# A change to a kernel

A Trainium2 kernel in Tile for eight cores. Each change is traced through the code before it is run; then its result is given, and at the end why.

## The inputs

From the reference program:

~~~python
kernel_name = 'mk_adj_ffn_d1_adj_r2_6ab273'
~~~

The reference program's inputs, by name, type and shape, before any split over the cores:

~~~text
x: bfloat16 [1354, 256]
adj: bfloat16 [1354, 1354]
L0_gnn_Wq: bfloat16 [256, 256]
L0_gnn_bq: bfloat16 [256]
L0_gnn_Wk: bfloat16 [256, 256]
L0_gnn_bk: bfloat16 [256]
L0_gnn_Wv: bfloat16 [256, 256]
L0_gnn_bv: bfloat16 [256]
L0_ffn_router_w: bfloat16 [256, 8]
L0_ffn_w1: bfloat16 [8, 256, 1024]
L0_ffn_b1: bfloat16 [8, 1024]
L0_ffn_w2: bfloat16 [8, 1024, 256]
L0_ffn_b2: bfloat16 [8, 256]
L0_ffn_gamma: bfloat16 [8, 256]
L0_ffn_beta: bfloat16 [8, 256]
~~~

## The kernel

This version passes the check below.

~~~python
import concourse.bass as bass
from concourse import mybir
AF = mybir.ActivationFunctionType
OP = mybir.AluOpType
AX = mybir.AxisListType
BF = mybir.dt.bfloat16
F32 = mybir.dt.float32
U32 = mybir.dt.uint32
ET = mybir.EngineType
N, D, F, E = 1354, 256, 1024, 8
NT = 11
TC = 170
HB = 85
C = 64
def input_shard_spec():
    return {}
def kernel(tc, ins, outs):
    nc = tc.nc
    with tc.sbuf_pool(name="sb", bufs=1) as sb, tc.psum_pool(name="ps", bufs=1) as ps:
        with tc.manual_schedule(engines={ET.PE, ET.DVE, ET.Activation, ET.Pool, ET.SP}):
            res = body(tc, nc, ins, sb, ps)
        gather(tc, nc, sb, res, outs[0])
def gather(tc, nc, sb, res, out):
    every = sb.tile([HB, 8, 2 * D], BF, name="every", tag="every")
    with tc.collective(replica_groups=[list(range(8))], shared_outs=[every[:]], sems=1) as cc:
        (recv,) = cc.sems
        inc = cc.remote_dma_broadcast_einops(every[:], res[:].rearrange("p h d -> p (h d)"), remote_sem=recv,
                                             repeat="R p f -> S p R f")
        cc.wait_inc(recv, inc, acquire=[every[:]])
    nc.sync.dma_start(out=out[:7 * TC, :].rearrange("(r h p) d -> p r h d", h=2, p=HB),
                      in_=every[:, :7, :].rearrange("p r (h d) -> p r h d", h=2))
    dup = 8 * TC - N
    nc.scalar.dma_start(out=out[7 * TC:N - HB, :], in_=every[dup:, 7, :D])
    nc.scalar.dma_start(out=out[N - HB:, :], in_=every[:, 7, D:])
def body(tc, nc, ins, sb, ps):
    V, S, G, T = nc.vector, nc.scalar, nc.gpsimd, nc.tensor
    def st(shape, dt=F32, name=None, bufs=1):
        return sb.tile(shape, dt, name=name, tag=name, bufs=bufs)
    nbuf = {"A": 2, "B": 4, "C": 1, "D": 1}
    def pt(tag, dt=F32):
        w = 512 if dt == F32 else 1024
        return ps.tile([128, w], dt, name="ps_" + tag + ("f" if dt == F32 else "h"), tag=tag, bufs=nbuf[tag])
    x_sb = st([128, NT, D], BF, "x_sb")
    adj = st([HB, 2, NT * 128], BF, "adj")
    xo = st([HB, 2, D], BF, "xo")
    wq = st([128, 2, D], BF, "wq")
    wk = st([128, 2, D], BF, "wk")
    wv = st([128, 2, D], BF, "wv")
    ones = st([128, 512], BF, "ones")
    V.memset(ones[:], 1.0)
    V.memset(x_sb[64:128, NT - 1, :], 0.0)
    idf = st([128, 128], F32, "idf")
    G.memset(idf[:], 0.0)
    G.affine_select(out=idf[:], in_=idf[:], compare_op=OP.not_equal, fill=1.0, base=0,
                    pattern=[[-1, 128]], channel_multiplier=1)
    G.memset(adj[:, :, N:], -1e30)
    def ldx(a, b):
        nc.sync.dma_start(out=x_sb[:, a:b, :], in_=ins["x"][a * 128:b * 128, :].rearrange("(t p) d -> p t d", p=128))
    ldx(0, 4)
    S.dma_start(out=wk[:], in_=ins["L0_gnn_Wk"].rearrange("(t p) d -> p t d", p=128))
    ldx(4, 8)
    S.dma_start(out=wq[:], in_=ins["L0_gnn_Wq"].rearrange("(t p) d -> p t d", p=128))
    pid = nc.sync.partition_id()
    start = nc.s_assert_within(pid * TC - (pid // 7) * (8 * TC - N), 0, N - TC,
                                skip_runtime_bounds_check_because="pid is in range(8)")
    nc.sync.dma_start(out=xo[:], in_=ins["x"][bass.ds(start, TC), :].rearrange("(h p) d -> p h d", p=HB))
    rw = st([128, 2, E], BF, "rw")
    S.dma_start(out=rw[:], in_=ins["L0_ffn_router_w"].rearrange("(t p) e -> p t e", p=128))
    ldx(8, 10)
    S.preload_act_table_set("natural_log_exp_and_others")
    nc.sync.dma_start(out=x_sb[:N - 1280, 10, :], in_=ins["x"][1280:N, :])
    nc.sync.dma_start(out=adj[:, :, :N], in_=ins["adj"][bass.ds(start, TC), :].rearrange("(h p) j -> p h j", p=HB))
    S.dma_start(out=wv[:], in_=ins["L0_gnn_Wv"].rearrange("(t p) d -> p t d", p=128))
    rows = st([64, 128], BF, "rows")
    S.dma_start(out=rows[:], in_=ins["L0_ffn_b1"].rearrange("e (t p) -> (e t) p", p=128))
    w1, w2 = [], []
    for e in range(E):
        w1.append(st([128, 2, F], BF, f"w1_{e}"))
        w2.append(st([128, 8, D], BF, f"w2_{e}"))
        nc.sync.dma_start(out=w1[e][:], in_=ins["L0_ffn_w1"][e].rearrange("(t p) f -> p t f", p=128))
        nc.sync.dma_start(out=w2[e][:], in_=ins["L0_ffn_w2"][e].rearrange("(t p) d -> p t d", p=128))
    epa = st([128, 1], F32, "epa")
    V.memset(epa[:], 1e-5)
    epb = st([128, 1], F32, "epb")
    V.memset(epb[:], 1e-6)
    idb = st([128, 128], BF, "idb")
    V.tensor_copy(out=idb[:], in_=idf[:])
    id2 = st([HB, HB], BF, "id2")
    V.tensor_scalar(out=id2[:], in0=idf[:HB, :HB], scalar1=2.0, scalar2=None, op0=OP.mult)
    nid = st([HB, HB], F32, "nid")
    V.tensor_scalar(out=nid[:], in0=idf[:HB, :HB], scalar1=-1.0, scalar2=None, op0=OP.mult)
    bqc = st([128, 2], BF, "bqc")
    G.dma_start(out=bqc[:], in_=ins["L0_gnn_bq"].rearrange("(t p) -> p t", p=128))
    bvc = st([128, 2], BF, "bvc")
    G.dma_start(out=bvc[:], in_=ins["L0_gnn_bv"].rearrange("(t p) -> p t", p=128))
    bv = st([1, D], BF, "bv")
    G.dma_start(out=bv[:], in_=ins["L0_gnn_bv"].rearrange("(o d) -> o d", o=1))
    acc = pt("D")
    wb = [acc]
    def W(n, cols=512):
        for _ in range(n):
            T.matmul(out=wb[0][:, :cols], lhsT=ones[:, :128], rhs=ones[:, :cols], start=True, stop=True,
                     skip_group_check=True)
    def rstd(o, var, eps):
        S.activation(out=o, in_=var, func=AF.Ln, bias=eps)
        S.activation(out=o, in_=o, func=AF.Exp, scale=-0.5)
    class LN:
        def __init__(self, src, n, parts, name):
            self.src, self.n, self.parts = src, n, parts
            self.bs = st([parts, n, 6], F32, name + "_bs")
            self.mv = st([parts, n, 2], F32, name + "_mv")
            self.rs = st([parts, n], F32, name + "_rs")
            self.nm = st([parts, n], F32, name + "_nm")
        def stat(self, *idx):
            for i in idx:
                V.bn_stats(out=self.bs[:, i, :], in_=self.src[:, i, :])
        def aggr(self):
            for i in range(self.n):
                V.bn_aggr(out=self.mv[:, i, :], in_=self.bs[:, i, :])
        def stats(self):
            self.stat(*range(self.n))
            self.aggr()
        def rstd(self):
            rstd(self.rs[:], self.mv[:, :, 1], epa[:self.parts, :])
        def nmr(self):
            G.tensor_tensor(out=self.nm[:], in0=self.mv[:, :, 0], in1=self.rs[:], op=OP.mult)
            G.tensor_scalar(out=self.nm[:], in0=self.nm[:], scalar1=-1.0, scalar2=None, op0=OP.mult)
        def norm(self, eng, out, i):
            if eng == "A":
                S.activation(out=out, in_=self.src[:, i, :], func=AF.Identity, bias=self.nm[:, i:i + 1],
                             scale=self.rs[:, i:i + 1])
            else:
                (V if eng == "V" else G).tensor_scalar(out=out, in0=self.src[:, i, :], scalar1=self.mv[:, i, 0:1],
                                                       scalar2=self.rs[:, i:i + 1], op0=OP.subtract, op1=OP.mult)
    xn = st([128, NT, D], BF, "xn")
    xnT = st([128, 2, NT * 128], BF, "xnT")
    lg0 = LN(x_sb[:, 0:4, :], 4, 128, "ln0")
    lg1 = LN(x_sb[:, 4:8, :], 4, 128, "ln1")
    lg2 = LN(x_sb[:, 8:11, :], 3, 128, "ln2")
    lgo = LN(xo, 2, HB, "lno")
    xno = st([HB, 2, D], BF, "xno")
    xnoT = st([128, 2, TC], BF, "xnoT")
    def norm(lg, a, i, eng):
        lg.norm(eng, xn[:, a + i, :], i)
    def tr(a, n):
        p = pt("A", BF)
        for i in range(n):
            for dt in range(2):
                T.transpose(out=p[:, dt * 512 + i * 128:dt * 512 + (i + 1) * 128],
                            in_=xn[:, a + i, dt * 128:(dt + 1) * 128], identity=idb[:])
        return p
    def ev(p, a, n, eng):
        o = xnT[:, :, a * 128:(a + n) * 128]
        i = p[:].rearrange("p (t j) -> p t j", t=2)[:, :, :n * 128]
        V.tensor_copy(out=o, in_=i) if eng == "V" else S.copy(out=o, in_=i)
    W(8)
    lg0.stats()
    lg1.stat(0, 1)
    lgo.stats()
    gm = st([128, 2, D], BF, "gm")
    pg = pt("C")
    for dt in range(2):
        for ot in range(2):
            T.matmul(out=pg[:, dt * D:(dt + 1) * D], lhsT=wq[:, ot, dt * 128:(dt + 1) * 128], rhs=wk[:, ot, :],
                     start=(ot == 0), stop=(ot == 1))
    pc = pt("B")
    for dt in range(2):
        T.matmul(out=pc[:, 0:E], lhsT=ones[:, :128], rhs=rw[:, dt, :], start=(dt == 0), stop=(dt == 1))
    T.matmul(out=pc[:, 64:128], lhsT=rows[:], rhs=idb[:64, :64], start=True, stop=True)
    for dt in range(2):
        for ot in range(2):
            T.matmul(out=pc[:, 16 + dt:17 + dt], lhsT=wk[:, ot, dt * 128:(dt + 1) * 128],
                     rhs=bqc[:, ot:ot + 1], start=(ot == 0), stop=(ot == 1))
    W(5)
    lg0.rstd()
    lg0.nmr()
    norm(lg0, 0, 3, "G")
    norm(lg0, 0, 0, "V")
    norm(lg0, 0, 2, "V")
    S.mul(out=gm[:], in_=pg[:].rearrange("p (t d) -> p t d", t=2), mul=1.0 / 16)
    norm(lg0, 0, 1, "A")
    lgo.rstd()
    bcol = st([128, 64], F32, "bcol")
    S.copy(out=bcol[:], in_=pc[:, 64:128])
    lg1.stat(2, 3)
    for h in range(2):
        lgo.norm("V", xno[:, h, :], h)
    lg1.aggr()
    rwc = st([128, 2, E], F32, "rwc")
    rwp = st([128, 2, 2, E], BF, "rwp")
    for dt in range(2):
        V.scalar_tensor_tensor(out=rwc[:, dt, :], in0=pc[:, 0:E], scalar=-1.0 / D, in1=rw[:, dt, :],
                               op0=OP.mult, op1=OP.add)
    kb = st([128, 2], F32, "kb")
    V.tensor_scalar(out=kb[:], in0=pc[:, 16:18], scalar1=1.0 / 16, scalar2=None, op0=OP.mult)
    p0 = tr(0, 2)
    ev(p0, 0, 2, "A")
    W(1, 256)
    p1 = tr(2, 2)
    ev(p1, 2, 2, "A")
    W(1)
    p = pt("C", BF)
    for h in range(2):
        for dt in range(2):
            T.transpose(out=p[:, dt * 256 + h * 86:dt * 256 + h * 86 + HB],
                        in_=xno[:, h, dt * 128:(dt + 1) * 128], identity=idb[:HB, :HB])
    for h in range(2):
        V.tensor_copy(out=xnoT[:, :, h * HB:(h + 1) * HB],
                      in_=p[:, :512].rearrange("p (t i) -> p t i", t=2)[:, :, h * 86:h * 86 + HB])
    G.tensor_copy(out=rwp[:, :, 0, :], in_=rwc[:])
    G.tensor_tensor(out=rwp[:, :, 1, :], in0=rwc[:], in1=rwp[:, :, 0, :], op=OP.subtract)
    lg1.rstd()
    lg1.nmr()
    W(2)
    tT = st([128, 2, TC], BF, "tT")
    ptt = [pt("C"), pt("B")]
    for dt2 in range(2):
        for dt in range(2):
            T.matmul(out=ptt[dt2][:, :TC], lhsT=gm[:, dt, dt2 * 128:(dt2 + 1) * 128],
                     rhs=xnoT[:, dt, :], start=(dt == 0), stop=(dt == 1))
    norm(lg1, 4, 2, "G")
    lg2.stat(0, 1)
    norm(lg1, 4, 1, "A")
    V.tensor_scalar(out=tT[:, 0, :], in0=ptt[0][:, :TC], scalar1=kb[:, 0:1], scalar2=None, op0=OP.add)
    S.activation(out=tT[:, 1, :], in_=ptt[1][:, :TC], func=AF.Identity, bias=kb[:, 1:2])
    norm(lg1, 4, 0, "V")
    lg2.stat(2)
    lg2.aggr()
    norm(lg1, 4, 3, "A")
    lg2.rstd()
    lg2.nmr()
    b1r = st([128, E, 128], BF, "b1r")
    G.memset(b1r[:], 0.0)
    G.dma_start(out=b1r[0:4, :, :], in_=ins["L0_ffn_b1"][:, :F // 2].rearrange("e (t p) -> t e p", p=128))
    gam = st([E, D], BF, "gam")
    G.dma_start(out=gam[:], in_=ins["L0_ffn_gamma"][:, :])
    rows2 = st([16, 128], BF, "rows2")
    G.dma_start(out=rows2[:], in_=ins["L0_ffn_b2"].rearrange("e (t p) -> (e t) p", p=128))
    bet = st([E, D], BF, "bet")
    G.dma_start(out=bet[:], in_=ins["L0_ffn_beta"][:, :])
    groups = [(0, 3), (3, 6), (6, 9), (9, 11)]
    sc = []
    mx4 = st([128, 4, TC], F32, "mx4")
    def sadj(b):
        t0, t1 = groups[b]
        p = pt("B")
        sc.append(p)
        for t in range(t0, t1):
            o = (t - t0) * TC
            for h in range(2):
                T.matmul(out=p[:, o + h * HB:o + (h + 1) * HB], lhsT=adj[:, h, t * 128:(t + 1) * 128], rhs=id2[:],
                         start=(t == t0 and h == 0), stop=False)
    def scores(b):
        t0, t1 = groups[b]
        for t in range(t0, t1):
            o = (t - t0) * TC
            for dt in range(2):
                T.matmul(out=sc[b][:, o:o + TC], lhsT=xnT[:, dt, t * 128:(t + 1) * 128], rhs=tT[:, dt, :],
                         start=False, stop=(t == t1 - 1 and dt == 1))
    def smax(b):
        t0, t1 = groups[b]
        V.tensor_reduce(out=mx4[:, b, :], in_=sc[b][:, :(t1 - t0) * TC].rearrange("p (t i) -> p i t", i=TC),
                        axis=AX.X, op=OP.max)
    def mmax(b, eng):
        eng.tensor_tensor(out=mx4[:, 0, :], in0=mx4[:, 0, :], in1=mx4[:, b, :], op=OP.max)
    for b in range(4):
        sadj(b)
    W(1)
    scores(0)
    p2 = tr(4, 2)
    ev(p2, 4, 2, "A")
    norm(lg2, 8, 0, "V")
    norm(lg2, 8, 2, "V")
    norm(lg2, 8, 1, "A")
    smax(0)
    W(1)
    p3 = tr(6, 2)
    ev(p3, 6, 2, "A")
    scores(1)
    p4 = tr(8, 2)
    ev(p4, 8, 2, "A")
    smax(1)
    mmax(1, V)
    p5 = tr(10, 1)
    ev(p5, 10, 1, "A")
    scores(2)
    smax(2)
    mmax(2, V)
    scores(3)
    smax(3)
    mmax(3, V)
    eq = st([128, 4, 128], BF, "eq")
    G.affine_select(out=eq[:], in_=ones[:, :].rearrange("p (q r) -> p q r", q=4), compare_op=OP.is_ge, fill=0.0,
                    base=0, pattern=[[128, 4], [1, 128]], channel_multiplier=-C)
    G.affine_select(out=eq[:], in_=eq[:], compare_op=OP.is_ge, fill=0.0, base=C - 1,
                    pattern=[[-128, 4], [-1, 128]], channel_multiplier=C)
    tri = st([HB, HB], BF, "tri")
    G.affine_select(out=tri[:], in_=ones[:HB, :HB], compare_op=OP.is_ge, fill=0.0, base=0,
                    pattern=[[1, HB]], channel_multiplier=-1)
    ioe = st([HB, E], F32, "ioe")
    G.iota(ioe[:], pattern=[[1, E]], base=0, channel_multiplier=0, allow_small_or_imprecise_dtypes=True)
    iot = st([HB, C, E], BF, "iot")
    G.iota(iot[:], pattern=[[1, C], [0, E]], base=1, channel_multiplier=0, allow_small_or_imprecise_dtypes=True)
    pw = pt("A", BF)
    for dt in range(2):
        for ot in range(2):
            T.transpose(out=pw[:, dt * D + ot * 128:dt * D + (ot + 1) * 128],
                        in_=wv[:, ot, dt * 128:(dt + 1) * 128], identity=idb[:])
    for dt in range(2):
        for h in range(2):
            T.transpose(out=pw[:, 512 + dt * 256 + h * 86:512 + dt * 256 + h * 86 + HB],
                        in_=xo[:, h, dt * 128:(dt + 1) * 128], identity=idb[:HB, :HB])
    xoT = st([128, 2, 172], BF, "xoT")
    S.copy(out=xoT[:], in_=pw[:, 512:].rearrange("p (t i) -> p t i", t=2)[:, :, :172])
    wvT = st([128, 2, D], BF, "wvT")
    S.copy(out=wvT[:], in_=pw[:, :2 * D].rearrange("p (t d) -> p t d", t=2))
    W(5)
    pm_ = pt("C")
    for h in range(2):
        T.transpose(out=pm_[:HB, h * 128:(h + 1) * 128], in_=mx4[:, 0, h * HB:(h + 1) * HB], identity=idf[:])
    mx = st([HB, 2], F32, "mx")
    V.tensor_reduce(out=mx[:], in_=pm_[:HB, :256].rearrange("p (h j) -> p h j", h=2), axis=AX.X, op=OP.max)
    nmd = st([HB, 2, HB], BF, "nmd")
    V.tensor_tensor(out=nmd[:], in0=nid[:].unsqueeze(1).to_broadcast([HB, 2, HB]),
                    in1=mx[:].unsqueeze(2).to_broadcast([HB, 2, HB]), op=OP.mult)
    pv = pt("A")
    for dt in range(2):
        for ot in range(2):
            for k in range(2):
                T.matmul(out=pv[:, dt * E:(dt + 1) * E], lhsT=wv[:, ot, dt * 128:(dt + 1) * 128],
                         rhs=rwp[:, ot, k, :], start=(ot == 0 and k == 0), stop=(ot == 1 and k == 1),
                         skip_group_check=True)
    W(1)
    wvr = st([128, 2, 2, E], BF, "wvr")
    wvp = pv[:, :2 * E].rearrange("p (t e) -> p t e", t=2)
    V.tensor_copy(out=wvr[:, :, 0, :], in_=wvp)
    V.tensor_tensor(out=wvr[:, :, 1, :], in0=wvp, in1=wvr[:, :, 0, :], op=OP.subtract)
    P = st([128, NT, TC], BF, "P")
    for b, (t0, t1) in enumerate(groups):
        n = t1 - t0
        T.matmul(out=sc[b][:, :n * TC], lhsT=ones[:HB, :128],
                 rhs=nmd[:].rearrange("p h i -> p (h i)").unsqueeze(1).to_broadcast([HB, n, TC]),
                 start=False, stop=True, skip_group_check=True)
        S.activation(out=P[:, t0:t1, :], in_=sc[b][:, :n * TC].rearrange("p (t i) -> p t i", i=TC), func=AF.Exp)
    for h in range(2):
        T.matmul(out=acc[:HB, h * D:(h + 1) * D], lhsT=ones[0:1, :HB], rhs=bv[:], start=(h == 0), stop=False,
                 skip_group_check=True)
        T.matmul(out=acc[:HB, h * D:(h + 1) * D], lhsT=idb[:HB, :HB], rhs=xo[:, h, :], start=False, stop=False,
                 skip_group_check=True)
    pu = [pt("A"), pt("A")]
    prs = pt("C")
    def uacc(b):
        for t in range(*groups[b]):
            for dt in range(2):
                T.matmul(out=pu[dt][:, :TC], lhsT=xn[:, t, dt * 128:(dt + 1) * 128], rhs=P[:, t, :],
                         start=(t == 0), stop=(t == NT - 1))
            T.matmul(out=prs[:, :TC], lhsT=ones[:, :128], rhs=P[:, t, :], start=(t == 0), stop=(t == NT - 1))
    uacc(0)
    pl = pt("B")
    for h in range(2):
        for dt in range(2):
            for k in range(2):
                o = pl[:HB, h * E:(h + 1) * E]
                T.matmul(out=o, lhsT=xoT[:, dt, h * 86:h * 86 + HB], rhs=rwp[:, dt, k, :],
                         start=(h == 0 and dt == 0 and k == 0), stop=False, skip_group_check=True)
                T.matmul(out=o, lhsT=bvc[:, dt:dt + 1].to_broadcast([128, HB]), rhs=rwp[:, dt, k, :],
                         start=False, stop=False, skip_group_check=True)
    uacc(1)
    uacc(2)
    uacc(3)
    wb[0] = pt("B")
    uT = st([128, 2, TC], BF, "uT")
    rsi = st([128, TC], F32, "rsi")
    V.reciprocal(out=rsi[:], in_=prs[:, :TC])
    for dt in range(2):
        V.tensor_tensor(out=uT[:, dt, :], in0=pu[dt][:, :TC], in1=rsi[:], op=OP.mult)
    W(2)
    for h in range(2):
        for dt in range(2):
            for k in range(2):
                T.matmul(out=pl[:HB, h * E:(h + 1) * E], lhsT=uT[:, dt, h * HB:(h + 1) * HB],
                         rhs=wvr[:, dt, k, :], start=False, stop=(dt == 1 and k == 1 and h == 1), skip_group_check=True)
    for h in range(2):
        for dt in range(2):
            T.matmul(out=acc[:HB, h * D:(h + 1) * D], lhsT=uT[:, dt, h * HB:(h + 1) * HB], rhs=wvT[:, dt, :],
                     start=False, stop=(dt == 1), skip_group_check=True)
    x1 = acc[:HB, :].rearrange("p (h d) -> p h d", h=2)
    gamb = st([128, 4, D], BF, "gamb")
    for q2 in range(2):
        p = pt("B")
        for k in range(2):
            T.matmul(out=p[:, k * D:(k + 1) * D], lhsT=eq[:E, 2 * q2 + k, :], rhs=gam[:], start=True, stop=True)
        S.copy(out=gamb[:, 2 * q2:2 * q2 + 2, :], in_=p[:].rearrange("p (t d) -> p t d", t=2))
    lx = LN(x1, 2, HB, "lx")
    v8 = st([HB, 2, 8], F32, "v8")
    i8 = st([HB, 2, 8], U32, "i8")
    for h in range(2):
        V.max(out=v8[:, h, :], in_=pl[:HB, h * E:(h + 1) * E])
    for h in range(2):
        V.max_index(out=i8[:, h, :], in_max=v8[:, h, :], in_values=pl[:HB, h * E:(h + 1) * E])
    mk = st([HB, 2, 2, E], BF, "mk")
    V.tensor_tensor(out=mk[:], in0=ioe[:].unsqueeze(1).unsqueeze(1).to_broadcast([HB, 2, 2, E]),
                    in1=i8[:, :, 0:2].rearrange("p h k -> p k h").unsqueeze(3).to_broadcast([HB, 2, 2, E]),
                    op=OP.is_equal)
    ms = st([HB, 2, E], BF, "ms")
    V.tensor_tensor(out=ms[:], in0=mk[:, 0], in1=mk[:, 1], op=OP.add)
    lx.stats()
    W(2)
    pp = pt("A")
    T.matmul(out=pp[:HB, 0:E], lhsT=tri[:], rhs=ms[:, 0, :], start=True, stop=True)
    T.matmul(out=pp[:HB, E:2 * E], lhsT=tri[:], rhs=ms[:, 1, :], start=True, stop=False)
    T.matmul(out=pp[:HB, E:2 * E], lhsT=ones[:HB, :HB], rhs=ms[:, 0, :], start=False, stop=True)
    W(3)
    lx.rstd()
    lx.nmr()
    xf = st([HB, 2, D], BF, "xf")
    lx.norm("A", xf[:, 0, :], 0)
    lx.norm("A", xf[:, 1, :], 1)
    p2c = pt("C")
    T.matmul(out=p2c[:, :16], lhsT=rows2[:], rhs=idb[:16, :16], start=True, stop=True)
    b2c = st([128, 16], F32, "b2c")
    S.copy(out=b2c[:], in_=p2c[:, :16])
    pm = st([HB, 2, E], BF, "pm")
    V.tensor_tensor(out=pm[:], in0=pp[:HB, :2 * E].rearrange("p (h e) -> p h e", h=2), in1=ms[:], op=OP.mult)
    sel = st([HB, 2, C, E], BF, "sel")
    for h in range(2):
        V.tensor_tensor(out=sel[:, h], in0=iot[:], in1=pm[:, h, :].unsqueeze(1).to_broadcast([HB, C, E]),
                        op=OP.is_equal)
    xs = st([128, 2, E, C], BF, "xs")
    for dt in range(2):
        p = pt("B")
        for h in range(2):
            T.matmul(out=p[:], lhsT=xf[:, h, dt * 128:(dt + 1) * 128], rhs=sel[:, h].rearrange("p c e -> p (c e)"),
                     start=(h == 0), stop=(h == 1))
        i = p[:].rearrange("p (c e) -> p e c", e=E)
        if dt == 0:
            V.tensor_copy(out=xs[:, dt], in_=i)
        else:
            S.copy(out=xs[:, dt], in_=i)
    xsb = st([128, 2, E, C], BF, "xsb")
    for dt in range(2):
        G.tensor_tensor(out=xsb[:, dt], in0=xs[:, dt],
                        in1=b2c[:].rearrange("p (e t) -> p t e", t=2)[:, dt, :].unsqueeze(2).to_broadcast([128, E, C]),
                        op=OP.add)
    dl = st([HB, 2], F32, "dl")
    V.tensor_tensor(out=dl[:], in0=v8[:, :, 1], in1=v8[:, :, 0], op=OP.subtract)
    V.tensor_tensor(out=dl[:], in0=dl[:], in1=lx.rs[:], op=OP.mult)
    g2 = st([HB, 2, 2], F32, "g2")
    ex = st([HB, 2], F32, "ex")
    S.activation(out=ex[:], in_=dl[:], func=AF.Exp)
    V.tensor_scalar(out=dl[:], in0=ex[:], scalar1=1.0, scalar2=None, op0=OP.add)
    V.reciprocal(out=g2[:, 0, :], in_=dl[:])
    V.tensor_tensor(out=g2[:, 1, :], in0=ex[:], in1=g2[:, 0, :], op=OP.mult)
    wm = st([HB, 2, 2, E], F32, "wm")
    G.tensor_tensor(out=wm[:], in0=mk[:], in1=g2[:].unsqueeze(3).to_broadcast([HB, 2, 2, E]), op=OP.mult)
    wt = st([HB, 2, E], BF, "wt")
    G.tensor_tensor(out=wt[:], in0=wm[:, 0], in1=wm[:, 1], op=OP.add)
    ws = st([HB, 2, E, C], BF, "ws")
    for h in range(2):
        G.tensor_tensor(out=ws[:, h], in0=sel[:, h].rearrange("p c e -> p e c"),
                        in1=wt[:, h, :].unsqueeze(2).to_broadcast([HB, E, C]), op=OP.mult)
    hTs, pzs, zts = {}, {}, {}
    def Hst(e):
        hT = hTs[e] = st([128, 8, C], BF, "hT", bufs=3)
        pa, pb = pt("B"), pt("B")
        for ft in range(4, 8):
            for dt in range(2):
                T.matmul(out=pa[:, (ft - 4) * C:(ft - 3) * C], lhsT=w1[e][:, dt, ft * 128:(ft + 1) * 128],
                         rhs=xs[:, dt, e, :], start=(ft == 4 and dt == 0), stop=(ft == 7 and dt == 1))
        T.matmul(out=pb[:, :4 * C], lhsT=b1r[:, e, :], rhs=eq[:, 0:2, :].rearrange("p q r -> p (q r)"),
                 start=True, stop=False)
        for ft in range(4):
            for dt in range(2):
                T.matmul(out=pb[:, ft * C:(ft + 1) * C], lhsT=w1[e][:, dt, ft * 128:(ft + 1) * 128],
                         rhs=xs[:, dt, e, :], start=False, stop=(ft == 3 and dt == 1))
        for ft in range(4, 8):
            S.activation(out=hT[:, ft, :], in_=pa[:, (ft - 4) * C:(ft - 3) * C], func=AF.Relu,
                         bias=bcol[:, e * 8 + ft:e * 8 + ft + 1])
        V.tensor_scalar(out=hT[:, 0:4, :], in0=pb[:, :4 * C].rearrange("p (t c) -> p t c", c=C),
                        scalar1=0.0, scalar2=None, op0=OP.max)
    def Zst(e):
        q, e2 = divmod(e, 2)
        if e2 == 0:
            pzs[q] = pt("A")
        pz, hT = pzs[q], hTs[e]
        for ft in range(8):
            for dt in range(2):
                o = dt * 128 + e2 * C
                T.matmul(out=pz[:, o:o + C], lhsT=w2[e][:, ft, dt * 128:(dt + 1) * 128], rhs=hT[:, ft, :],
                         start=(e2 == 0 and ft == 0 and dt == 0), stop=(e2 == 1 and dt == 1 and ft == 7))
        if e2 == 1:
            zT = zts[q] = st([128, 2, 2, C], BF, "zT", bufs=2)
            V.tensor_tensor(out=zT[:], in0=pz[:, :256].rearrange("p (t e c) -> p t e c", t=2, e=2),
                            in1=xsb[:, :, e - 1:e + 1, :], op=OP.add)
    zgs = {}
    def Tst(q):
        z = pt("C")
        zT = zts[q]
        for dt in range(2):
            T.matmul(out=z[:, dt * 128:(dt + 1) * 128], lhsT=zT[:, dt].rearrange("p e c -> p (e c)"), rhs=idb[:], start=True, stop=True)
        for h in range(2):
            T.matmul(out=z[:, 256 + h * HB:256 + (h + 1) * HB],
                     lhsT=ws[:, h, 2 * q:2 * q + 2, :].rearrange("p e c -> p (e c)"), rhs=idb[:HB, :HB],
                     start=True, stop=True)
        bs = st([128, 6], F32, "zbs", bufs=2)
        mv = st([128, 2], F32, "zmv", bufs=2)
        rs = st([128, 1], F32, "zrs", bufs=2)
        V.bn_stats(out=bs[:], in_=z[:, :D])
        V.bn_aggr(out=mv[:], in_=bs[:])
        rstd(rs[:], mv[:, 1:2], epb[:])
        zg = st([128, D], BF, "zg", bufs=2)
        V.scalar_tensor_tensor(out=zg[:], in0=z[:, :D], scalar=mv[:, 0:1], in1=gamb[:, q, :],
                               op0=OP.subtract, op1=OP.mult)
        wsT = st([128, TC], BF, "wsT", bufs=2)
        S.activation(out=wsT[:], in_=z[:, 256:256 + TC], func=AF.Copy, scale=rs[:])
        zgs[q] = zg, wsT
    def ACC(q):
        zg, wsT = zgs[q]
        for h in range(2):
            T.matmul(out=acc[:HB, h * D:(h + 1) * D], lhsT=wsT[:, h * HB:(h + 1) * HB], rhs=zg[:],
                     start=False, stop=(q == 3), skip_group_check=True)
    W(1)
    Hst(0)
    Hst(1)
    Zst(0)
    p = pt("C")
    for h in range(2):
        T.matmul(out=p[:E, h * HB:(h + 1) * HB], lhsT=wt[:, h, :], rhs=idb[:HB, :HB], start=True, stop=True)
    wtT = st([E, TC], BF, "wtT")
    S.copy(out=wtT[:], in_=p[:E, :TC])
    Hst(2)
    Zst(1)
    for h in range(2):
        T.matmul(out=acc[:HB, h * D:(h + 1) * D], lhsT=wtT[:, h * HB:(h + 1) * HB], rhs=bet[:],
                 start=False, stop=False, skip_group_check=True)
    Hst(3)
    Zst(2)
    Tst(0)
    Hst(4)
    Zst(3)
    ACC(0)
    Hst(5)
    Zst(4)
    Tst(1)
    Hst(6)
    Zst(5)
    ACC(1)
    Hst(7)
    Zst(6)
    Tst(2)
    Zst(7)
    ACC(2)
    Tst(3)
    ACC(3)
    res = st([HB, 2, D], BF, "res")
    V.tensor_copy(out=res[:, 0, :], in_=acc[:HB, :D])
    S.copy(out=res[:, 1, :], in_=acc[:HB, D:])
    return res
~~~

## The check

Each version is built for the chip and then run in the instruction-level simulator with its race detector on. The run must end, and the outputs must be finite and agree with the reference within bounds. A version can fail by a data race, a semaphore race, a deadlock, NaN or inf, wrong values, a read of memory that it has not written, or a refusal by the build. The simulator fills memory that was never written with NaN and refuses most reads of bytes that still belong to an earlier tile. Tile gives a tile its slot at its first write; tiles of one tag take their slots in the order in which the code first writes them, while other ready work may be reordered; a deadlock over slots is found when the kernel is built. The race detector takes semaphore waits and drains, with what follows from them, as order. Queue order serves between TensorE's matmuls and transposes, except in the row-tile case below; on another engine it does not order a compute instruction's write after an earlier compute instruction's read, whatever the distance. It also counts as data races, when nothing orders them, two engines on one PSUM bank and 32-partition quadrant, reads included; two matmuls from different row tiles of one tiling mode into one bank and quadrant; and two Pool instructions in which different Q7 cores both read or both write the same 16 partitions, the cores being counted from each operand's start partition. A wait on an engine's compute instruction covers its earlier compute instructions. Most reads of SBUF or PSUM bytes last written under another tensor's name are refused, padding included.

## Change 1, to the kernel above

~~~diff
--- before.py
+++ after.py
@@ -314,7 +314,12 @@
     S.copy(out=xoT[:], in_=pw[:, 512:].rearrange("p (t i) -> p t i", t=2)[:, :, :172])
     wvT = st([128, 2, D], BF, "wvT")
     S.copy(out=wvT[:], in_=pw[:, :2 * D].rearrange("p (t d) -> p t d", t=2))
-    W(5)
+    W(2)
+    for h in range(2):
+        T.matmul(out=acc[:HB, h * D:(h + 1) * D], lhsT=ones[0:1, :HB], rhs=bv[:], start=(h == 0), stop=False,
+                 skip_group_check=True)
+        T.matmul(out=acc[:HB, h * D:(h + 1) * D], lhsT=idb[:HB, :HB], rhs=xo[:, h, :], start=False, stop=False,
+                 skip_group_check=True)
     pm_ = pt("C")
     for h in range(2):
         T.transpose(out=pm_[:HB, h * 128:(h + 1) * 128], in_=mx4[:, 0, h * HB:(h + 1) * HB], identity=idf[:])
@@ -330,7 +335,17 @@
                 T.matmul(out=pv[:, dt * E:(dt + 1) * E], lhsT=wv[:, ot, dt * 128:(dt + 1) * 128],
                          rhs=rwp[:, ot, k, :], start=(ot == 0 and k == 0), stop=(ot == 1 and k == 1),
                          skip_group_check=True)
-    W(1)
+    wb[0] = pt("A")
+    W(2)
+    cx = pt("C")
+    for h in range(2):
+        for dt in range(2):
+            for k in range(2):
+                o = cx[:HB, 256 + h * E:256 + (h + 1) * E]
+                T.matmul(out=o, lhsT=xoT[:, dt, h * 86:h * 86 + HB], rhs=rwp[:, dt, k, :],
+                         start=(h == 0 and dt == 0 and k == 0), stop=False, skip_group_check=True)
+                T.matmul(out=o, lhsT=bvc[:, dt:dt + 1].to_broadcast([128, HB]), rhs=rwp[:, dt, k, :],
+                         start=False, stop=False, skip_group_check=True)
     wvr = st([128, 2, 2, E], BF, "wvr")
     wvp = pv[:, :2 * E].rearrange("p (t e) -> p t e", t=2)
     V.tensor_copy(out=wvr[:, :, 0, :], in_=wvp)
@@ -342,39 +357,26 @@
                  rhs=nmd[:].rearrange("p h i -> p (h i)").unsqueeze(1).to_broadcast([HB, n, TC]),
                  start=False, stop=True, skip_group_check=True)
         S.activation(out=P[:, t0:t1, :], in_=sc[b][:, :n * TC].rearrange("p (t i) -> p t i", i=TC), func=AF.Exp)
-    for h in range(2):
-        T.matmul(out=acc[:HB, h * D:(h + 1) * D], lhsT=ones[0:1, :HB], rhs=bv[:], start=(h == 0), stop=False,
-                 skip_group_check=True)
-        T.matmul(out=acc[:HB, h * D:(h + 1) * D], lhsT=idb[:HB, :HB], rhs=xo[:, h, :], start=False, stop=False,
-                 skip_group_check=True)
     pu = [pt("A"), pt("A")]
-    prs = pt("C")
     def uacc(b):
+        for t in range(*groups[b]):
+            T.matmul(out=cx[:, :TC], lhsT=ones[:, :128], rhs=P[:, t, :], start=False, stop=(t == NT - 1),
+                     skip_group_check=True)
         for t in range(*groups[b]):
             for dt in range(2):
                 T.matmul(out=pu[dt][:, :TC], lhsT=xn[:, t, dt * 128:(dt + 1) * 128], rhs=P[:, t, :],
                          start=(t == 0), stop=(t == NT - 1))
-            T.matmul(out=prs[:, :TC], lhsT=ones[:, :128], rhs=P[:, t, :], start=(t == 0), stop=(t == NT - 1))
-    uacc(0)
-    pl = pt("B")
-    for h in range(2):
-        for dt in range(2):
-            for k in range(2):
-                o = pl[:HB, h * E:(h + 1) * E]
-                T.matmul(out=o, lhsT=xoT[:, dt, h * 86:h * 86 + HB], rhs=rwp[:, dt, k, :],
-                         start=(h == 0 and dt == 0 and k == 0), stop=False, skip_group_check=True)
-                T.matmul(out=o, lhsT=bvc[:, dt:dt + 1].to_broadcast([128, HB]), rhs=rwp[:, dt, k, :],
-                         start=False, stop=False, skip_group_check=True)
-    uacc(1)
-    uacc(2)
-    uacc(3)
+    for b in range(4):
+        uacc(b)
     wb[0] = pt("B")
     uT = st([128, 2, TC], BF, "uT")
     rsi = st([128, TC], F32, "rsi")
-    V.reciprocal(out=rsi[:], in_=prs[:, :TC])
+    S.activation(out=rsi[:], in_=cx[:, :TC], func=AF.Ln)
+    S.activation(out=rsi[:], in_=rsi[:], func=AF.Exp, scale=-1.0)
     for dt in range(2):
         V.tensor_tensor(out=uT[:, dt, :], in0=pu[dt][:, :TC], in1=rsi[:], op=OP.mult)
     W(2)
+    pl = cx[:, 256:256 + 2 * E]
     for h in range(2):
         for dt in range(2):
             for k in range(2):
@@ -385,12 +387,6 @@
             T.matmul(out=acc[:HB, h * D:(h + 1) * D], lhsT=uT[:, dt, h * HB:(h + 1) * HB], rhs=wvT[:, dt, :],
                      start=False, stop=(dt == 1), skip_group_check=True)
     x1 = acc[:HB, :].rearrange("p (h d) -> p h d", h=2)
-    gamb = st([128, 4, D], BF, "gamb")
-    for q2 in range(2):
-        p = pt("B")
-        for k in range(2):
-            T.matmul(out=p[:, k * D:(k + 1) * D], lhsT=eq[:E, 2 * q2 + k, :], rhs=gam[:], start=True, stop=True)
-        S.copy(out=gamb[:, 2 * q2:2 * q2 + 2, :], in_=p[:].rearrange("p (t d) -> p t d", t=2))
     lx = LN(x1, 2, HB, "lx")
     v8 = st([HB, 2, 8], F32, "v8")
     i8 = st([HB, 2, 8], U32, "i8")
@@ -405,27 +401,35 @@
     ms = st([HB, 2, E], BF, "ms")
     V.tensor_tensor(out=ms[:], in0=mk[:, 0], in1=mk[:, 1], op=OP.add)
     lx.stats()
-    W(2)
+    lx.rstd()
+    W(1)
     pp = pt("A")
     T.matmul(out=pp[:HB, 0:E], lhsT=tri[:], rhs=ms[:, 0, :], start=True, stop=True)
     T.matmul(out=pp[:HB, E:2 * E], lhsT=tri[:], rhs=ms[:, 1, :], start=True, stop=False)
     T.matmul(out=pp[:HB, E:2 * E], lhsT=ones[:HB, :HB], rhs=ms[:, 0, :], start=False, stop=True)
     W(3)
-    lx.rstd()
-    lx.nmr()
+    pm = st([HB, 2, E], BF, "pm")
+    V.tensor_tensor(out=pm[:], in0=pp[:HB, :2 * E].rearrange("p (h e) -> p h e", h=2), in1=ms[:], op=OP.mult)
+    sel = st([HB, 2, C, E], BF, "sel")
+    def mksel(h):
+        V.tensor_tensor(out=sel[:, h], in0=iot[:], in1=pm[:, h, :].unsqueeze(1).to_broadcast([HB, C, E]),
+                        op=OP.is_equal)
+    mksel(0)
+    V.scalar_tensor_tensor(out=lx.nm[:], in0=lx.mv[:, :, 0], scalar=-1.0, in1=lx.rs[:], op0=OP.mult, op1=OP.mult)
     xf = st([HB, 2, D], BF, "xf")
     lx.norm("A", xf[:, 0, :], 0)
+    mksel(1)
     lx.norm("A", xf[:, 1, :], 1)
+    gamb = st([128, 4, D], BF, "gamb")
+    for q2 in range(2):
+        p = pt("B")
+        for k in range(2):
+            T.matmul(out=p[:, k * D:(k + 1) * D], lhsT=eq[:E, 2 * q2 + k, :], rhs=gam[:], start=True, stop=True)
+        S.copy(out=gamb[:, 2 * q2:2 * q2 + 2, :], in_=p[:].rearrange("p (t d) -> p t d", t=2))
     p2c = pt("C")
     T.matmul(out=p2c[:, :16], lhsT=rows2[:], rhs=idb[:16, :16], start=True, stop=True)
     b2c = st([128, 16], F32, "b2c")
     S.copy(out=b2c[:], in_=p2c[:, :16])
-    pm = st([HB, 2, E], BF, "pm")
-    V.tensor_tensor(out=pm[:], in0=pp[:HB, :2 * E].rearrange("p (h e) -> p h e", h=2), in1=ms[:], op=OP.mult)
-    sel = st([HB, 2, C, E], BF, "sel")
-    for h in range(2):
-        V.tensor_tensor(out=sel[:, h], in0=iot[:], in1=pm[:, h, :].unsqueeze(1).to_broadcast([HB, C, E]),
-                        op=OP.is_equal)
     xs = st([128, 2, E, C], BF, "xs")
     for dt in range(2):
         p = pt("B")
@@ -433,10 +437,11 @@
             T.matmul(out=p[:], lhsT=xf[:, h, dt * 128:(dt + 1) * 128], rhs=sel[:, h].rearrange("p c e -> p (c e)"),
                      start=(h == 0), stop=(h == 1))
         i = p[:].rearrange("p (c e) -> p e c", e=E)
-        if dt == 0:
-            V.tensor_copy(out=xs[:, dt], in_=i)
-        else:
-            S.copy(out=xs[:, dt], in_=i)
+        for e0 in (0, 4):
+            if dt == 0:
+                V.tensor_copy(out=xs[:, dt, e0:e0 + 4], in_=i[:, e0:e0 + 4])
+            else:
+                S.copy(out=xs[:, dt, e0:e0 + 4], in_=i[:, e0:e0 + 4])
     xsb = st([128, 2, E, C], BF, "xsb")
     for dt in range(2):
         G.tensor_tensor(out=xsb[:, dt], in0=xs[:, dt],
@@ -497,16 +502,20 @@
         z = pt("C")
         zT = zts[q]
         for dt in range(2):
-            T.matmul(out=z[:, dt * 128:(dt + 1) * 128], lhsT=zT[:, dt].rearrange("p e c -> p (e c)"), rhs=idb[:], start=True, stop=True)
+            T.matmul(out=z[:, dt * 128:(dt + 1) * 128], lhsT=zT[:, dt].rearrange("p e c -> p (e c)"), rhs=idb[:],
+                     start=True, stop=True)
         for h in range(2):
             T.matmul(out=z[:, 256 + h * HB:256 + (h + 1) * HB],
                      lhsT=ws[:, h, 2 * q:2 * q + 2, :].rearrange("p e c -> p (e c)"), rhs=idb[:HB, :HB],
                      start=True, stop=True)
         bs = st([128, 6], F32, "zbs", bufs=2)
         mv = st([128, 2], F32, "zmv", bufs=2)
-        rs = st([128, 1], F32, "zrs", bufs=2)
         V.bn_stats(out=bs[:], in_=z[:, :D])
         V.bn_aggr(out=mv[:], in_=bs[:])
+        zgs[q] = z, mv
+    def Rst(q):
+        z, mv = zgs[q]
+        rs = st([128, 1], F32, "zrs", bufs=2)
         rstd(rs[:], mv[:, 1:2], epb[:])
         zg = st([128, D], BF, "zg", bufs=2)
         V.scalar_tensor_tensor(out=zg[:], in0=z[:, :D], scalar=mv[:, 0:1], in1=gamb[:, q, :],
@@ -537,20 +546,24 @@
     Zst(2)
     Tst(0)
     Hst(4)
+    Rst(0)
     Zst(3)
-    ACC(0)
     Hst(5)
     Zst(4)
+    ACC(0)
     Tst(1)
     Hst(6)
+    Rst(1)
     Zst(5)
-    ACC(1)
     Hst(7)
     Zst(6)
+    ACC(1)
     Tst(2)
     Zst(7)
+    Rst(2)
+    Tst(3)
+    Rst(3)
     ACC(2)
-    Tst(3)
     ACC(3)
     res = st([HB, 2, D], BF, "res")
     V.tensor_copy(out=res[:, 0, :], in_=acc[:HB, :D])
~~~

### Trace

1. The diff, hunk by hunk.
- `W(5)` becomes `W(2)`, and the bias and residual matmuls into `acc` (tag D) move up.
- `W(1)` becomes `wb[0] = pt("A")` with `W(2)`. A new `cx = pt("C")` receives the router matmuls at columns 256 to 271.
- `pl` (tag B) and `prs` (tag C) go. Row sums go to `cx[:, :TC]` with `start=False`, and the reciprocal becomes Ln and Exp on ScalarE.
- `pl` becomes `cx[:, 256:272]`.
- `gamb` moves down, `lx.rstd()` moves up, and `lx.nmr()` becomes one VectorE operation.
- `pm` and `sel` move up, with `mksel(h)`.
- The `xs` evacuation splits into expert halves.
- `Tst` splits into `Tst` and `Rst`, and the calls are reordered.

2. `acc` first. The remaining `W(2)` writes `acc` before the `start=True` bias matmul on the same TensorE queue. Later `W` calls go to `wb[0] = pt("A")`, then `pt("B")`. Could a warm-up erase the residual? No `W` targets tag D after the rebinding, and the `pv` section before it holds none. The group covers `[:85]` throughout, so quadrants 0 to 2 are cleared once at h=0; h=1 overwrites columns 256 to 511 and then accumulates. This closes.

3. Tag A has two slots. `pw` and `pv` take them; the warm-up tile needs `pw` back, whose readers are the two `S.copy` calls already issued. `pu[0]` and `pu[1]` between them need `pv`, read by the two `wvr` operations written before `uacc`. They also need the warm-up tile, whose last access is its `W(2)`. `pp` follows the `uT` multiplies that read `pu`. There is no cycle.

4. Tag B has four slots. `sc[0..3]` hold all four until their Exp reads. Then come `wb[0]`, two `gamb` tiles, two `xs` tiles and the `Hst` pairs. The final `W(1)` keeps `wb[0]` live past the `xs` tiles. Is there a slot for the second `xs` tile? Slots come from a free pool, and the first `gamb` tile is released by its copy before any instruction needs the `W(1)`. This closes.

5. Tag C has one slot: `pg`, the bf16 transpose tile, `ptt[0]`, `pm_`, `cx`, `p2c`, the `wtT` tile, then z0 to z3. `cx` waits for `mx`'s reduce on `pm_`. `p2c` waits for `max_index`, the last reader of `pl`. For the split, the order is Tst(0), Rst(0), Tst(1), Rst(1), Tst(2), Rst(2), Tst(3), Rst(3), so each z has its last reader before the next one's first write. No deadlock.

6. Now the written-bits in `cx`. The only `start=True` is
`o = cx[:HB, 256 + h * E:256 + (h + 1) * E]` with `start=(h == 0 and dt == 0 and k == 0)`.
Its output has 85 partitions. The Trainium skill's PSUM page states that such a matmul clears bits over the whole 2 KiB bank but only on the quadrants written, here ceil(85/32)*32 = 96 partitions. Partitions 96 to 127 keep their bits.

7. The row sum is
`T.matmul(out=cx[:, :TC], lhsT=ones[:, :128], rhs=P[:, t, :], start=False, ...)`.
It covers 128 partitions, columns 0 to 169. On partitions 0 to 95, t=0 finds clear bits and overwrites, t=1 adds, and t=10 finishes. What does t=0 find on partitions 96 to 127?

8. Earlier tenants of that bank answer it. `pm_` writes `pm_[:HB, ...]`, again 85 partitions, so it leaves quadrant 3 alone. Before it, `ptt[0][:, :TC]` was written on all 128 partitions by matmuls with `start=(dt == 0)`: bits set on columns 0 to 169 of quadrant 3, holding the `tT` projection. No line between writes that quadrant of bank C: `pv` and `wb[0]` are tag A. So at t=0 the row sum accumulates onto `ptt[0]`'s values, in all 170 columns of partitions 96 to 127.

9. Does the old version do this? There `prs` had `start=(t == 0)` on 128 partitions, which cleared all four quadrants. The diff removes that clear and `skip_group_check=True` lets the group through.

10. Consequence: the add takes in bytes last written under an earlier tile. If taken as a read, it is refused. If the values merely add, `rsi[96:128]` becomes 1/(sum + stale projection), and the error spreads through `uT` features 96 to 127 and 224 to 255 into logits and `acc`. Its size depends on unprinted input scales; a sum much larger than the projection would hide it, and a negative total would give NaN in Ln.

11. Other uses of `cx`. ScalarE reads columns 0 to 169 while later matmuls write columns 256 to 271. Those matmuls take `uT`, which follows `rsi`, so the bank is not shared at one time. VectorE's reads of `pl` follow the last of them.

12. `lx.nm`: `scalar_tensor_tensor` takes `mv` and `rs`, both SBUF from partition 0, with `rs` written by the moved `lx.rstd()` before it. `mksel(0)` and `mksel(1)` are issued before the `xs` matmuls that read `sel`. Each `xs` half of four experts is written before `Hst`, and each dt's tile has a single reading engine.

13. Two-slot tiles: `zg` of Rst(2) replaces that of Rst(0), read by ACC(0) earlier; Rst(3) follows ACC(1). `zmv` of Tst(2) follows Rst(0). `gamb` is written before Rst(0). These hold.

14. Weighing: the missing clear of quadrant 3 is certain on every schedule, since TensorE writes land in issue order. It is met first at the row sum's first matmul, as an accumulation onto another tile's bytes; wrong values are the second possibility, and a small numerical effect is the route to a pass. The forecast is a refused use of an earlier tile's data.

Verdict before the run: it reads memory that it has not written, or goes out of bounds (chance of passing: 30 in 100).

### Result

The version read memory that it had not written, or went out of bounds.

~~~text
concourse.bass_interp.WorkerFailure: Worker process crashed during simulation: 1 (exit code 1), 2 (exit code 1), 3 (exit code 1), 4 (exit code 1), 5 (exit code 1), 6 (exit code 1), 7 (exit code 1), 8 (exit code 1)
Worker 1 raised RuntimeError: Attempt to read data for psum tensor ps_Cf_461 (id: 21) accessed memory that's potentially conflicting with
- ps_Cf_300 (line 42, id: 7)
(The other workers' errors are in this exception's `raised`, and on stderr.)
~~~

## Trying a fix

Steps 6 to 9 found this fault. The PSUM tiles counted in code order make `ps_Cf_461` (id 21) `cx` and `ps_Cf_300` (id 7) `ptt[0]`. A 128-partition clear outside columns 0 to 169 must precede the router matmuls, whose sums a later clear would lose.

~~~diff
--- before.py
+++ after.py
@@ -339,4 +339,6 @@
     W(2)
     cx = pt("C")
+    T.matmul(out=cx[:, 272:273], lhsT=ones[:, :128], rhs=ones[:, :1], start=True, stop=True,
+             skip_group_check=True)
     for h in range(2):
         for dt in range(2):
~~~

The new matmul clears all four quadrants and sets bits only in column 272, which nothing reads. The first row sum therefore overwrites columns 0 to 169 on every partition. The router's own 85-partition clear comes before any sum and does no harm. No slot or buffer is added. What remains is a fault hidden until now, such as a routing choice altered by the Ln and Exp reciprocal or a race in the split `Tst`; both look unlikely. Chance of passing: 86 in 100.

The patched version passed the check.

The run confirms that clearing all four quadrants before the row sum ends the refusal; the patched version was not run on a chip. It cures the fault and gives up no part of the change, at the cost of one matmul. "must precede the router matmuls" is too strict: the first router matmul could make the clear itself with a 128-partition output, and a clear that writes partitions 96 to 127 alone could also come after the router matmuls, as long as it comes before the row sum. With the patch, the first router matmul's own `start=True` is redundant.

## Why change 1 failed

The Trainium skill's PSUM page gives the deciding rule: a matmul with `start=True` clears written-bits over its whole bank, but only on the 32-partition quadrants that it writes. Before the change `prs` had its own group, with `start=(t == 0)` on 128 partitions, and the router sums stood in another tile. By the same page a chip would add the stale projection into the softmax sums and raise no error.

The trace in hindsight. The forecast was right. Steps 6 to 8 decided it, and they hold. The result settles step 10's doubt over whether the add counts as a refused read or merely changes values: the simulator refuses it. How far the numbers would move, and whether Ln would meet a negative total, stays not run. The slot and release arguments of steps 3 to 5 and 13 agree with the patched version, which keeps those lines and passes.

To carry over. When accumulation groups are merged into one PSUM bank under a single `start=True`, check that this matmul's output reaches every 32-partition quadrant that later `start=False` matmuls write, and find which earlier tile last set the bits in any it misses.
